# A change to a kernel

A Trainium2 kernel in raw Bass. Each change is traced through the code before it is run; then its result is given, and at the end why.

## The kernel

This version passes the check below. Parts that the changes do not touch are left out, as marked.

~~~python
from contextlib import ExitStack
import numpy as np
import concourse.bass as bass
from concourse import mybir
ALU = mybir.AluOpType
ACT = mybir.ActivationFunctionType
F32 = mybir.dt.float32
F32R = mybir.dt.float32r
BF16 = mybir.dt.bfloat16
U32 = mybir.dt.uint32
I32 = mybir.dt.int32
AX = mybir.AxisListType
ds = bass.ds
P = 128
# ... lines 15 to 17 left out
SCALE = float(HEAD_DIM) ** -0.5
LAYER_DEPTH = 0.5
META = 4
SKIP = 1 << 20
def adaln_block(nc, x_in, w_qkv, b_cols, w_proj, b_proj, gate_col, cam_w0, cam_w1,
                router_t, gu_t, down_t, sh_gu_t, sh_down_t, c_t, w_mod, out):
    B, S, D = x_in.shape
    NE = router_t.shape[1]
    F = down_t.shape[1]
    FS = sh_down_t.shape[0]
    KD = D // P
    TT = S // P
    T = B * S
    NPAIR = B // 2
    NT = (2 * T + NE * (P - 1)) // P
    REGION = T + P
    ROW = D + META
    FH = F // 2
    FT = [(f, min(P, FS - f)) for f in range(0, FS, P)]
    UNR = 3
    assert D == KD * P == 256 and S == TT * P == 256 and NT % UNR == 0 and F <= 256
    with ExitStack() as ctx:
# ... lines 40 to 43 left out
        def sem(name):
            return ctx.enter_context(nc.semaphore(name))
# ... lines 46 to 137 left out
        s_lt_done = sem("lt_done")
        s_both_ready = sem("both_ready")
        s_rank_done = sem("rank_done")
# ... lines 141 to 154 stand in the diff
        s_res_ready = sem("res_ready")
        s_x1b0_in = sem("x1b0_in")
        s_x1b1_in = sem("x1b1_in")
# ... lines 158 to 165 left out
        s_pad_out = sem("pad_out")
# ... lines 167 to 189 left out
        s_y2_in = sem("y2_in")
        s_y3_in = sem("y3_in")
        s_y4_in = sem("y4_in")
# ... lines 193 to 202 stand in the diff
        routed_out = nc.dram_tensor("routed_out", (2 * T, D), F32, kind="Internal").ap()
        ident = sb("ident", [P, P])
        before = sb("before", [P, P], BF16)
# ... lines 206 to 208 left out
        eidx = sb("eidx", [P, NE])
# ... lines 210 to 219 left out
        h2all = sb("h2all", [P, B * TT, ROW])
# ... lines 221 to 225 left out
        pad_u = sb("pad_u", [1, NE], I32)
# ... lines 227 to 238 left out
        with ExitStack() as early:
            def tb(name, shape, dt=F32):
                return early.enter_context(nc.sbuf_tensor(name, shape, dt))
            wmod_s = tb("wmod_s", [P, KD, 6 * D])
            cT = tb("cT", [P, KD, B])
            cS = tb("cS", [P, KD, B])
            stage = tb("stage", [P, 4 * D * KD + KD * NE + KD * 2 * FS + len(FT) * D])
            modS = tb("modS", [B, 6 * D])
            mrow = tb("mrow", [B, 5, D])
            bvrep = tb("bvrep", [P, KD, B])
            gsgn = tb("gsgn", [B, 2, D])
            bprow = tb("bprow", [B, D])
# ... lines 251 to 256 left out
            with nc.Block() as block:
# ... lines 258 to 276 left out
                def _(pool):
# ... lines 278 to 293 left out
                    for t, step in ((eidx, 1), (erow, REGION), (step128, P), (tidx, 1)):
# ... lines 295 to 322 left out
                def _(dve):
                    dve.wait_ge(s_cols_in, 16 * 5)
                    dve.tensor_copy(bvrep[:], cols[:, 2 * KD:3 * KD].unsqueeze(2).to_broadcast([P, KD, B])).then_inc(s_bvrep_ready, 1)
                    dve.wait_ge(s_c_exp, 1)
                    dve.tensor_scalar(cS[:], cS[:], 1.0, None, ALU.add).then_inc(s_c_chain, 1)
# ... lines 328 to 330 left out
                    dve.tensor_tensor(cS[:], cS[:], cT[:], ALU.mult).then_inc(s_silu_c, 1)
                    dve.scalar_tensor_tensor(lw[:, 2:3], lw[:, 1:2], LAYER_DEPTH, lw[:, 0:1],
                                             ALU.mult, ALU.add).then_inc(s_lw_sum, 1)
                    dve.tensor_scalar(cols[:, KD:2 * KD], cols[:, KD:2 * KD], SCALE, None, ALU.mult).then_inc(s_cols_ready, 1)
                    dve.tensor_tensor(cols[:, 3 * KD + 1:3 * KD + 2], cols[:, 3 * KD:3 * KD + 1],
                                      cols[:, 2 * KD:2 * KD + 1], ALU.mult).then_inc(s_cols_ready, 1)
                    dve.wait_ge(s_lw_exp, 1)
                    dve.tensor_scalar(lw[:, 3:4], lw[:, 3:4], 1.0, None, ALU.add).then_inc(s_c_chain, 1)
# ... lines 339 to 342 left out
                    dve.tensor_scalar(q3[:, :, D:2 * D], q3[:, :, D:2 * D], SCALE, None, ALU.mult).then_inc(s_kscaled, 1)
                    dve.wait_ge(s_whi, 1)
                    dve.tensor_tensor(wqkv[1][:, :, 0:D], q3[:, :, 0:D], wqkv[0][:, :, 0:D].bitcast(F32),
                                      ALU.subtract).then_inc(s_wlo, 1)
                    dve.wait_ge(s_kscaled, 1)
                    dve.wait_ge(s_whi, 2)
                    dve.tensor_tensor(wqkv[1][:, :, D:3 * D], q3[:, :, D:3 * D], wqkv[0][:, :, D:3 * D].bitcast(F32),
                                      ALU.subtract).then_inc(s_wlo, 1)
# ... lines 351 to 354 left out
                    for n, g in enumerate((2, 5)):
                        src = modS[:, g * D:(g + 1) * D]
                        dve.tensor_scalar(gsgn[:, n, :], src, 0.0, 2.0, ALU.is_ge, ALU.mult).then_inc(s_guard, 1)
                        dve.scalar_tensor_tensor(mrow[:, 4 * n, :], src, -1.0, src, ALU.mult, ALU.max).then_inc(s_guard, 1)
# ... lines 359 to 362 left out
                    for n in range(2):
                        dve.scalar_tensor_tensor(mrow[:, 4 * n, :], gsgn[:, n, :], 1.0, mrow[:, 4 * n, :],
                                                 ALU.subtract, ALU.mult).then_inc(s_guard, 1)
                    dve.tensor_scalar(mrow[:, 2, :], modS[:, 4 * D:5 * D], 1.0, None, ALU.add).then_inc(s_guard, 1)
# ... lines 367 to 369 left out
                    dve.tensor_tensor(bprow[:], bprow[:], psum[4][0:B, 0:D], ALU.add).then_inc(s_bp_ready, 1)
                    dve.wait_ge(s_bp_ready, 1)
                    dve.tensor_tensor(mrow[:, 1, :], mrow[:, 0, :], bprow[:], ALU.mult).then_inc(s_mrow_ready, 1)
# ... lines 373 to 375 left out
                    dve.tensor_scalar(sacol[:, KD:2 * KD, :], mt[:, KD:2 * KD, :], 1.0, None, ALU.add).then_inc(s_sacol_ready, 1)
                    for n, (name, dst) in enumerate((("proj", wproj), ("rt", wrt), ("sgu", wsgu))):
                        dve.wait_ge(s_whi, 3 + n)
                        dve.tensor_tensor(dst[1][:], staged(name).rearrange("p (k n) -> p k n", k=KD),
                                          dst[0][:].bitcast(F32), ALU.subtract).then_inc(s_wlo, 1)
                    d3 = staged("sd").rearrange("p (k n) -> p k n", k=len(FT))
                    for j, (f, m) in enumerate(FT):
                        dve.wait_ge(s_whi, 6 + j)
                        dve.tensor_tensor(wsd[1][0:m, j, :], d3[0:m, j, :], wsd[0][0:m, j, :].bitcast(F32),
                                          ALU.subtract).then_inc(s_wlo, 1)
# ... lines 386 to 405 left out
        with ExitStack() as attention:
            def tb(name, shape, dt=F32):
                return attention.enter_context(nc.sbuf_tensor(name, shape, dt))
            def two(name, shape, dt=F32):
                return [tb(f"{name}{u}", shape, dt) for u in range(2)]
# ... lines 411 to 537 left out
            def act_copy(act, ready, b, dst, src, done):
                act.wait_ge(ready, b + 1)
                act.activation(dst, src, ACT.Copy).then_inc(done, 1)
# ... lines 541 to 568 left out
            def dve_lo(dve, ready, b, src, hi, lo, done):
                dve.wait_ge(ready, b + 1)
                dve.tensor_tensor(lo, src, hi.bitcast(F32), ALU.subtract).then_inc(done, 1)
            def dve_h(dve, b, u):
# ... lines 573 to 575 left out
                dve.tensor_tensor(hT[u][1][:], ht[u][:], hT[u][0][:].bitcast(F32), ALU.subtract).then_inc(s_h_lo, 1)
# ... lines 577 to 585 left out
            def dve_qp(dve, b, u):
                dve.wait_ge(s_tanh_done, b + 1)
                dve.wait_ge(s_qf_ready, b + 1)
                dve.scalar_tensor_tensor(qf[u][:], th[u][:], lw[:, 3:4], qf[u][:], ALU.mult, ALU.add).then_inc(s_qp_ready, 1)
# ... lines 590 to 612 left out
            def dve_normalise(dve, p, rstd, src, dst, mv, rs, done):
                dve.wait_ge(rstd, 2 * p + 2)
                for u in range(2):
# ... lines 616 to 619 left out
                    last.then_inc(done, 1)
            def pool_xg(pool, b, u):
                pool.wait_ge((s_xr0_in, s_xr1_in)[u], 8 * (b - u + 2))
                pool.wait_ge((s_mb0_in, s_mb1_in)[u], 8 * (b - u + 2))
                pool.tensor_tensor(xr[u][:], xr[u][:], mb[u][:, 1:2, :].to_broadcast([P, TT, D]), ALU.add).then_inc(s_xg_ready, 1)
            def pool_rstd(pool, p, var, mv, rs, rstd):
                pool.wait_ge(var, p + 1)
                pool.tensor_tensor(rs[:], mv[:, :, 1], eps_t[:], ALU.add).then_inc(rstd, 1)
                pool.wait_ge(rstd, 2 * p + 1)
                pool.tensor_tensor(rs[:], rs[:], minus_half[:], ALU.pow).then_inc(rstd, 1)
            def pool_qf(pool, b, u):
                pool.wait_ge(s_qk_lo, b + 1)
                pool.tensor_tensor(qf[u][:], QT[u][0][:, 0, :].bitcast(F32), QT[u][1][:, 0, :].bitcast(F32),
                                   ALU.add).then_inc(s_qf_ready, 1)
            def pool_x1(pool, b, u):
                pool.wait_ge(s_xg_ready, b + 1)
                pool.wait_ge(s_y_ready, b + 1)
                pool.tensor_tensor(xr[u][:], xr[u][:], yb[u][:], ALU.add).then_inc(s_x1_ready, 1)
            def pool_h2(pool, b, u):
# ... lines 639 to 641 left out
                pool.tensor_tensor(h2[u][:], yb[u][:], mb[u][:, 2:3, :].to_broadcast([P, TT, D]), ALU.mult).then_inc(s_h2_chain, 1)
                pool.wait_ge(s_h2_chain, b + 1)
                pool.tensor_tensor(h2[u][:], h2[u][:], mb[u][:, 3:4, :].to_broadcast([P, TT, D]), ALU.add).then_inc(s_h2_ready, 1)
# ... lines 645 to 711 left out
            def act_post(act, p):
                for b, u in pair_of(p):
                    act_copy(act, s_h2t_done, b, h2T[0][:, :, ds(b * S, S)], bank(TR[u]), s_h2_hi)
                for b, u in pair_of(p):
                    act_copy(act, s_lg_done, b, lgall[0:NE, ds(b * S, S)], Sb[u][0:NE, 0:S], s_lg_copied)
# ... lines 717 to 757 left out
            def dve_h2_lo(dve, p):
                for b, u in pair_of(p):
                    dve_lo(dve, s_h2_hi, b, bank(TR[u]), h2T[0][:, :, ds(b * S, S)], h2T[1][:, :, ds(b * S, S)], s_h2_lo)
# ... lines 761 to 774 left out
            def sp_front(sp, p):
                for b, u in pair_of(p):
                    if not (type(p) is int and p == 0):
                        sp.wait_ge(s_xt_done, b - 1)
                    sp.dma_start(xa[u][:], x_in[ds(b, 1)].rearrange("o (t p) d -> p (o t) d", p=P)).then_inc((s_xa0_in, s_xa1_in)[u], 16)
            def sp_mid(sp, p, first):
                for b, u in pair_of(p):
                    if not first:
                        sp.wait_ge(s_h2_ready, b - 1)
                    sp.dma_start(mb[u][:], modrow[ds(b, 1), 0:4 * D].to_broadcast([P, 4 * D]).rearrange("p (j d) -> p j d", d=D)).then_inc((s_mb0_in, s_mb1_in)[u], 16)
                    if not first:
                        sp.wait_ge((s_x1_out0, s_x1_out1)[u], 8 * (b - u))
                    sp.dma_start(xr[u][:], x_in[ds(b, 1)].rearrange("o (t p) d -> p (o t) d", p=P)).then_inc((s_xr0_in, s_xr1_in)[u], 16)
            def sp_store(sp, p):
                for b, u in pair_of(p):
                    sp.wait_ge(s_x1_ready, b + 1)
                    sp.dma_start(x1_dram[ds(b, 1)].rearrange("o (t p) d -> p (o t) d", p=P), xr[u][:]).then_inc((s_x1_out0, s_x1_out1)[u], 16)
            def sp_keep(sp, p):
                for b, u in pair_of(p):
                    sp.wait_ge(s_h2_ready, b + 1)
                    sp.dma_start(h2all[:, ds(b * TT, TT), 0:D], h2[u][:]).then_inc((s_h2c0, s_h2c1)[u], 16)
            with nc.Block() as block:
                @block.sync
                def _(sp):
# ... lines 799 to 801 left out
                    with sp.Fori(1, NPAIR - 1) as p:
# ... lines 803 to 806 left out
                    p = NPAIR - 1
# ... lines 808 to 812 left out
                    for x in (s_x1_out0, s_x1_out1, s_h2c0, s_h2c1):
                        sp.wait_ge(x, 16 * NPAIR)
                @block.gpsimd
                def _(pool):
# ... lines 817 to 820 left out
                    with pool.Fori(1, NPAIR - 1) as p:
                        pool_turn(pool, p, True, True)
                    p = NPAIR - 1
# ... lines 824 to 828 left out
                def _(act):
# ... lines 830 to 834 left out
                    with act.Fori(1, NPAIR - 1) as p:
                        act_turn(act, p, True, True)
                    act_turn(act, NPAIR - 1, True, False)
                    act_post(act, NPAIR - 1)
                @block.vector
                def _(dve):
# ... lines 841 to 847 left out
                    with dve.Fori(1, NPAIR - 1) as p:
                        dve_turn(dve, p, True, True)
                    dve_turn(dve, NPAIR - 1, True, False)
                    p = NPAIR - 1
# ... lines 852 to 855 left out
                def _(pe):
                    pe_front(pe, 0)
                    pe_turn(pe, 0, False, True)
                    with pe.Fori(1, NPAIR - 1) as p:
                        pe_turn(pe, p, True, True)
                    pe_turn(pe, NPAIR - 1, True, False)
                    p = NPAIR - 1
# ... lines 863 to 867 left out
        with ExitStack() as ffn:
            def tb(name, shape, dt=F32):
                return ffn.enter_context(nc.sbuf_tensor(name, shape, dt))
            def ring(name, n, shape, dt=F32):
                return [tb(f"{name}{r}", shape, dt) for r in range(n)]
            def ring_hilo(name, n, shape):
                return [(tb(f"{name}{r}_hi", shape, F32R), tb(f"{name}{r}_lo", shape, F32R)) for r in range(n)]
            W1 = KD * 2 * F
            wgu = (tb("wgu_hi", [P, KD, NE * 2 * F], F32R), tb("wgu_lo", [P, KD, NE * 2 * F], F32R))
            wdn = (tb("wdn_hi", [FH, 2, NE * D], F32R), tb("wdn_lo", [FH, 2, NE * D], F32R))
            wstage = ring("wstage", 2, [P, W1 + 2 * D])
            res = tb("res", [P, B, TT, D])
# ... lines 880 to 885 left out
            xt_in = ring("xt_in", 4, [P, ROW])
            eT = [tuple(h[:, 0, q * S:(q + 1) * S].rearrange("p (k n) -> p k n", k=KD) for h in h2T) for q in range(4)]
            avT = [tuple(h[0:FH, 1, q * S:(q + 1) * S].rearrange("p (k n) -> p k n", k=2) for h in h2T) for q in range(2)]
            sg = [wstage[q][:, 0:F] for q in range(2)]
            av = [wstage[q][:, F:2 * F] for q in range(2)]
            yo = [wstage[q % 2][:, 2 * F + q // 2 * D:2 * F + (q // 2 + 1) * D] for q in range(4)]
# ... lines 892 to 894 left out
            NR = T // P
            NG = NE // 2
            taken = [0]
            def scratch(*shape):
                n = int(np.prod(shape))
                at = B // 2 * TT * D + taken[0]
                taken[0] += n
                flat = res[:].rearrange("p b t d -> p (b t d)")[:, at:at + n]
                names = "abc"[:len(shape)]
                return flat.rearrange(f"p ({' '.join(names)}) -> p {' '.join(names)}", **dict(zip(names, shape)))
            r_sc = scratch(NR, NE)
            r_mx = scratch(NR)
            r_gm = scratch(NR, NG)
            r_gt, r_eq = (lgall[:, i * NR * NE * NE:(i + 1) * NR * NE * NE].rearrange("p (t j i) -> p t j i", j=NE, i=NE)
                          for i in range(2))
            r_grank = scratch(NR, NG)
            r_rank = scratch(NR, NE)
            r_sel = scratch(2, NR, NE)
            r_both = scratch(NR, NE // 2).bitcast(BF16)
            r_pos = scratch(NR, NE)
            r_tmp = scratch(2, NR, NE)
# ... lines 916 to 921 stand in the diff
            r_tiles = scratch(NE)
# ... lines 923 to 929 stand in the diff
                return wstage[r][0:FH, W1:].rearrange("p (j n) -> p j n", j=2)
            def bank2(t, n=256):
                return t[:, 0:2 * n].rearrange("p (a n) -> p a n", a=2)
# ... lines 933 to 935 left out
            LOG = psum[6][:, 0:NR * NE]
            RNK = psum[7][:, 0:NR * NE]
            TOT = psum[7][:, NR * NE:(NR + 1) * NE]
            def pe_logits_t(pe):
                for j in range(NR):
                    last = pe.transpose(LOG[:, j * NE:(j + 1) * NE], lgall[0:NE, j * P:(j + 1) * P], ident[0:NE, 0:NE])
                last.then_inc(s_lt_done, 1)
            def pe_rank(pe):
                pe.wait_ge(s_both_ready, 1)
                pe.matmul(RNK, before[:], r_both.rearrange("p t e -> p (t e)"), start=True, stop=False)
                for j in range(NR - 1):
                    pe.matmul(RNK[:, (j + 1) * NE:].rearrange("p (t e) -> p t e", e=NE), ones[:],
                              r_both[:, j:j + 1, :].to_broadcast([P, NR - 1 - j, NE]), start=False, stop=(j == NR - 2))
                for j in range(NR):
                    last = pe.matmul(TOT, ones[:], r_both[:, j, :], start=(j == 0), stop=(j == NR - 1))
                last.then_inc(s_rank_done, 1)
            def dve_route_scores(dve):
                dve.wait_ge(s_lt_done, 1)
                L = LOG.rearrange("p (t e) -> p t e", e=NE)
                dve.tensor_reduce(r_mx, L, AX.X, ALU.max).then_inc(s_rt_a, 1)
                dve.wait_ge(s_rt_a, 1)
                dve.tensor_tensor(r_sc, L, r_mx.unsqueeze(2).to_broadcast([P, NR, NE]), ALU.subtract).then_inc(s_rt_a, 1)
            def act_route(act):
                act.wait_ge(s_rt_a, 2)
                act.activation(r_sc, r_sc, ACT.Exp).then_inc(s_rt_exp, 1)
            def dve_route_select(dve):
                k = [0]
                def done(ins):
                    ins.then_inc(s_rt_b, 1)
                    k[0] += 1
                    return k[0]
                dve.wait_ge(s_rt_exp, 1)
                n = done(dve.tensor_reduce(r_mx, r_sc, AX.X, ALU.add))
                dve.wait_ge(s_rt_b, n)
                n = done(dve.reciprocal(r_mx, r_mx))
                dve.wait_ge(s_rt_b, n)
                n = done(dve.tensor_tensor(r_sc, r_sc, r_mx.unsqueeze(2).to_broadcast([P, NR, NE]), ALU.mult))
                dve.wait_ge(s_rt_b, n)
                pairs = r_sc.rearrange("p t (g i) -> p t g i", i=2)
                n = done(dve.tensor_tensor(r_gm, pairs[:, :, :, 0], pairs[:, :, :, 1], ALU.max))
                dve.wait_ge(s_rt_b, n)
                def rank(vals, m, out_ap):
                    a = vals[:].unsqueeze(2).to_broadcast([P, NR, m, m])
                    c = vals[:].unsqueeze(3).to_broadcast([P, NR, m, m])
                    dve.tensor_tensor(r_gt[:, :, 0:m, 0:m], a, c, ALU.is_gt)
                    n = done(dve.tensor_tensor(r_eq[:, :, 0:m, 0:m], a, c, ALU.is_equal))
                    dve.wait_ge(s_rt_b, n)
                    n = done(dve.tensor_tensor(r_eq[:, :, 0:m, 0:m], r_eq[:, :, 0:m, 0:m],
                                               lower[:, 0:m, 0:m].unsqueeze(1).to_broadcast([P, NR, m, m]), ALU.mult))
                    dve.wait_ge(s_rt_b, n)
                    n = done(dve.tensor_tensor(r_gt[:, :, 0:m, 0:m], r_gt[:, :, 0:m, 0:m], r_eq[:, :, 0:m, 0:m], ALU.add))
                    dve.wait_ge(s_rt_b, n)
                    n = done(dve.tensor_reduce(out_ap, r_gt[:, :, 0:m, 0:m], AX.X, ALU.add))
                    dve.wait_ge(s_rt_b, n)
                rank(r_gm, NG, r_grank)
                n = done(dve.tensor_scalar(r_gm, r_grank, 2.0, None, ALU.is_lt))
                dve.wait_ge(s_rt_b, n)
                for i in range(2):
# ... lines 994 to 1022 stand in the diff
                dve.wait_ge(s_rt_c, n)
                for i in range(2):
                    last = dve.tensor_tensor(r_tmp[:, i], r_pos, r_sel[:, i], ALU.mult)
                n = done(last)
                dve.wait_ge(s_rt_c, n)
                n = done(dve.tensor_reduce(r_slot, r_tmp, AX.X, ALU.add))
                dve.wait_ge(s_rt_c, n)
                dve.tensor_copy(slot_u[:], r_slot).then_inc(s_slots_ready, 1)
            def dve_tables(dve):
                k = [1]
                def done(ins):
                    ins.then_inc(s_tab, 1)
                    k[0] += 1
                    return k[0]
                dve.wait_ge(s_tab, 1)
                dve.tensor_tensor(r_end, r_cnt.unsqueeze(2).to_broadcast([P, NE, T // P]),
                                  step128[:].unsqueeze(1).to_broadcast([P, NE, T // P]), ALU.is_gt)
                n = done(dve.tensor_tensor(r_last, r_cnt, erow[:], ALU.add))
                dve.wait_ge(s_tab, n)
                dve.tensor_copy(pad_u[:], r_last[0:1, :]).then_inc(s_pad_ready, 1)
                n = done(dve.tensor_reduce(r_tiles, r_end, AX.X, ALU.add))
                dve.wait_ge(s_tab, n)
                n = done(dve.tensor_copy(r_ends, r_tiles))
                dve.wait_ge(s_tab, n)
                for e in range(1, NE):
                    n = done(dve.tensor_tensor(r_ends[:, e:e + 1], r_ends[:, e - 1:e], r_tiles[:, e:e + 1], ALU.add))
                    dve.wait_ge(s_tab, n)
                n = done(dve.tensor_tensor(r_done, r_ends.unsqueeze(1).to_broadcast([P, NT, NE]),
                                           tidx[:].unsqueeze(2).to_broadcast([P, NT, NE]), ALU.is_le))
                dve.wait_ge(s_tab, n)
                n = done(dve.tensor_reduce(r_tab[:, 0, :], r_done, AX.X, ALU.add))
                dve.wait_ge(s_tab, n)
                n = done(dve.tensor_tensor(r_done, r_done, r_tiles.unsqueeze(1).to_broadcast([P, NT, NE]), ALU.mult))
                dve.wait_ge(s_tab, n)
                dve.tensor_scalar(eid_f[:], r_tab[:, 0, :], float(NE - 1), None, ALU.min)
                n = done(dve.tensor_reduce(r_tab[:, 1, :], r_done, AX.X, ALU.add))
                dve.wait_ge(s_tab, n)
                dve.tensor_tensor(r_tab[:, 1, :], tidx[:], r_tab[:, 1, :], ALU.subtract)
                dve.tensor_scalar(r_tab[:, 2, :], eid_f[:], float(REGION), None, ALU.mult)
                n = done(dve.tensor_scalar(r_tab[:, 3, :], r_tab[:, 0, :], float(NE), None, ALU.is_ge))
                dve.wait_ge(s_tab, n)
                n = done(dve.scalar_tensor_tensor(r_tab[:, 2, :], r_tab[:, 1, :], float(P), r_tab[:, 2, :], ALU.mult, ALU.add))
                dve.wait_ge(s_tab, n)
                n = done(dve.tensor_scalar(r_tab[:, 0, :], r_tab[:, 2, :], r_last[:, NE - 1:NE], -1.0, ALU.subtract, ALU.mult))
                dve.wait_ge(s_tab, n)
                n = done(dve.tensor_tensor(r_tab[:, 0, :], r_tab[:, 0, :], r_tab[:, 3, :], ALU.mult))
                dve.wait_ge(s_tab, n)
                n = done(dve.tensor_tensor(r_tab[:, 2, :], r_tab[:, 2, :], r_tab[:, 0, :], ALU.add))
# ... lines 1071 to 1073 left out
            def pool_scatter(pool):
                pool.wait_ge(s_slots_ready, 1)
                for j in range(NR):
                    for i in range(2):
# ... lines 1078 to 1098 stand in the diff
                sp.dma_start(x1b[u][:], x1_dram[ds(b, 1)].rearrange("o (t p) d -> p (o t) d", p=P)).then_inc((s_x1b0_in, s_x1b1_in)[u], 16)
            def pe_shared_up(pe, b, u, first):
                if not first:
                    pe.wait_ge(s_act_mul, len(FT) * (b - 1))
                for j, (f, m) in enumerate(FT):
                    for g in range(2):
                        for k in range(KD):
                            last = mm3(pe, GUb[u][j][0:m, g * S:(g + 1) * S],
                                       parts(wsgu, slice(None), k, slice(g * FS + f, g * FS + f + m)),
                                       parts(h2T, slice(None), k, ds(b * S, S)), k == 0, k == KD - 1)
# ... lines 1109 to 1111 left out
            def act_shared(act, b, u):
# ... lines 1113 to 1116 left out
                for j, (f, m) in enumerate(FT):
                    n = b * len(FT) + j
                    act.wait_ge(s_shgu_done, n + 1)
                    if not (type(n) is int and n < 2):
                        act.wait_ge(s_act_mul, n - 1)
                    act.activation(sact[SJ(u, j)][0:m, :], GUb[u][j][0:m, 0:S], ACT.Silu).then_inc(s_silu_done, 1)
# ... lines 1123 to 1129 stand in the diff
                    dve.tensor_tensor(aT[u][1][0:m, j, :], aact[SJ(u, j)][0:m, :], aT[u][0][0:m, j, :].bitcast(F32),
                                      ALU.subtract).then_inc(s_a_lo, 1)
                for j, (f, m) in enumerate(FT):
                    n = b * len(FT) + j
                    q = SJ(u, j)
                    dve.wait_ge(s_silu_done, n + 1)
                    if not (type(n) is int and n < 2):
                        dve.wait_ge(s_a_lo, n - 1)
# ... lines 1138 to 1144 stand in the diff
                pe.wait_ge(s_a_lo, len(FT) * (b + 1))
                for t in range(TT):
                    for j, (f, m) in enumerate(FT):
                        last = mm3(pe, DN[u][:, t * D:(t + 1) * D],
# ... lines 1149 to 1160 stand in the diff
                sp.wait_ge(s_table_ready, 1)
                row = sp.value_load(tile_u[0:1, 1, ds(t, 1)], min_val=0, max_val=NE * REGION - P)
                if not first:
                    sp.wait_ge(s_pad_out, 16 * NE)
                    sp.wait_ge(s_ea_ready, t - 3)
                sp.dma_start(xt_in[r][:], routed_in[ds(row, P), :]).then_inc(tile_sems[r], 16)
# ... lines 1167 to 1175 left out
            def pe_expert(pe, experts, t, r):
                pe.wait_ge(s_table_ready, 1)
                pe.reg_load(experts[r], tile_u[0:1, 0, ds(t, 1)])
            def expert_of(pe, experts, r):
                return pe.snap(experts[r], min_val=0, max_val=NE - 1)
            def pe_tile_up(pe, experts, t, r):
                e = expert_of(pe, experts, r)
                pe.wait_ge(s_ex_lo, t + 1)
                for k in range(KD):
                    last = mm3(pe, EGU[r % 2][:, 0:2 * F], parts(eT[r], slice(None), k),
                               parts(wgu, slice(None), k, ds(e * (2 * F), 2 * F)), k == 0, k == KD - 1)
# ... lines 1187 to 1192 left out
            def pe_tile_down(pe, experts, t, r):
                e = expert_of(pe, experts, r)
                pe.wait_ge(s_ea_lo, t + 1)
                for j in range(2):
                    last = mm3(pe, EDN[r % 2][:, 0:D], parts(avT[r % 2], slice(None), j),
                               parts(wdn, slice(None), j, ds(e * D, D)), j == 0, j == 1)
# ... lines 1199 to 1202 left out
            def act_tile_silu(act, t, r):
                act.wait_ge(s_egu_done, t + 1)
                act.activation(sg[r % 2], EGU[r % 2][:, 0:F], ACT.Silu).then_inc(s_esilu, 1)
# ... lines 1206 to 1208 left out
            def act_tile_out(act, t, r, first):
                act.wait_ge(s_edn_done, t + 1)
                if not first:
                    act.wait_ge(out_sems[r], 4 * (t - r))
                act.activation(yo[r], EDN[r % 2][:, 0:D], ACT.Copy).then_inc(s_ey_ready, 1)
            def dve_tile_in(dve, t, r):
                dve.wait_ge(s_ex_hi, t + 1)
                dve.tensor_tensor(eT[r][1], bank2(XTb[r % 2], P), eT[r][0].bitcast(F32), ALU.subtract).then_inc(s_ex_lo, 1)
            def dve_tile_meta(dve, t, r):
                q = r % 2
                dve.wait_ge(tile_sems[r], tile_wait(t, r))
                if not (type(t) is int and t < 4):
                    dve.wait_ge(out_sems[r], 4 * (t - r))
                dve.tensor_tensor(second[q][:], xt_in[r][:, D + 2:D + 3], eid_f[:, ds(t, 1)], ALU.not_equal).then_inc(s_esecond, 1)
                dve.wait_ge(s_esecond, t + 1)
                dve.scalar_tensor_tensor(wt[q][:], xt_in[r][:, D + 1:D + 2], second[q][:, 0:1], xt_in[r][:, D:D + 1],
                                         ALU.mult, ALU.add)
                dve.scalar_tensor_tensor(dest[r][:], second[q][:], float(T), xt_in[r][:, D + 3:D + 4],
                                         ALU.mult, ALU.add).then_inc(s_emeta, 1)
            def dve_tile_act(dve, t, r):
# ... lines 1229 to 1231 left out
                dve.scalar_tensor_tensor(av[q], sg[q], wt[q][:, 0:1], EGU[q][:, F:2 * F],
                                         ALU.mult, ALU.mult).then_inc(s_ea_ready, 1)
            def dve_tile_lo(dve, t, r):
                q = r % 2
                dve.wait_ge(s_ea_hi, t + 1)
                dve.tensor_tensor(avT[q][1], bank2(ATb[q], P)[0:FH], avT[q][0].bitcast(F32), ALU.subtract).then_inc(s_ea_lo, 1)
# ... lines 1238 to 1243 left out
            def steps(eng, one):
                for t in range(4):
                    one(t, t, t >= 1, True, True)
                with eng.Fori(1, (NT - 3) // 4) as i:
# ... lines 1248 to 1252 left out
            y_all = (h2all[:, :, 0:D].rearrange("p (b t) d -> p b t d", t=TT),
# ... lines 1254 to 1259 left out
            def final(eng, b, fin):
                eng.wait_ge(y_sems[b], 32)
                eng.tensor_tensor(y_all[0][:, b], y_all[0][:, b], y_all[1][:, b], ALU.add).then_inc(fin, 1)
                eng.wait_ge(fin, fin_count(b, 1))
                eng.tensor_tensor(y_all[0][:, b], y_all[0][:, b], gball[:, b].to_broadcast([P, TT, D]), ALU.mult).then_inc(fin, 1)
                eng.wait_ge(fin, fin_count(b, 2))
                eng.tensor_tensor(res[:, b], res[:, b], y_all[0][:, b], ALU.add).then_inc(fin, 1)
            with nc.Block() as block:
# ... lines 1268 to 1281 stand in the diff
                    with sp.Fori(1, (NT - 3) // 4) as i:
                        for v in range(4):
                            sp_tile(sp, 4 * i + v, v, False)
# ... lines 1285 to 1291 left out
                    for b in range(B):
                        sp.wait_ge(s_fin_pool if on_pool(b) else s_fin_dve, fin_count(b, 3))
                        sp.dma_start(out[b].rearrange("(t p) d -> p t d", p=P), res[:, b]).then_inc(s_stored, 16)
# ... lines 1295 to 1310 stand in the diff
                        if on_pool(b):
                            final(pool, b, s_fin_pool)
                @block.scalar
# ... lines 1314 to 1325 stand in the diff
                        if ahead:
                            act_tile_in(act, t + 3, (r + 3) % 4)
                        act_tile_act(act, t, r)
                        if back:
                            act_tile_out(act, t - 1, (r - 1) % 4, type(t) is int and t < 5)
# ... lines 1331 to 1333 left out
                    act_tile_in(act, 2, 2)
                    steps(act, one)
                    act_tile_out(act, LASTT, LASTT % 4, False)
# ... lines 1337 to 1356 stand in the diff
                            dve_tile_act(dve, t + 1, (r + 1) % 4)
                        if ahead:
                            dve_tile_in(dve, t + 3, (r + 3) % 4)
# ... lines 1360 to 1369 left out
                @block.tensor
                def _(pe):
                    experts = [pe.alloc_register(f"expert{q}") for q in range(4)]
# ... lines 1373 to 1380 stand in the diff
                    with pe.Fori(1, NPAIR - 1) as p:
                        for u in range(2):
                            pe_shared_up(pe, 2 * p + 1 + u, 1 - u, False)
# ... lines 1384 to 1387 left out
                    def one(t, r, back, up, ahead):
                        if up:
                            pe_tile_up(pe, experts, t + 1, (r + 1) % 4)
                        if not (type(t) is int and t >= NT - 2):
                            pe_expert(pe, experts, t + 2, (r + 2) % 4)
                        if ahead:
                            pe_tile_in(pe, t + 3, (r + 3) % 4)
# ... lines 1395 to 1401 stand in the diff
                    for t in range(2):
                        pe_expert(pe, experts, t, t)
                    pe_tile_up(pe, experts, 0, 0)
# ... lines 1405 to 1438 left out
~~~

## The check

Each version is built for the chip and then run in the instruction-level simulator with its race detector on. The run must end, and the outputs must be finite and agree with the reference within bounds. A version can fail by a data race, a semaphore race, a deadlock, NaN or inf, wrong values, a read of memory that it has not written, or a refusal by the build. The simulator fills memory that was never written with NaN and refuses most reads of bytes that still belong to an earlier tile.

## Change 1, to the kernel above

~~~diff
--- before.py
+++ after.py
@@ -141,14 +141,14 @@
         s_rt_a = sem("rt_a")
         s_rt_exp = sem("rt_exp")
         s_rt_b = sem("rt_b")
-        s_sel_ready = sem("sel_ready")
         s_rt_c = sem("rt_c")
         s_tab = sem("tab")
         s_slots_ready = sem("slots_ready")
         s_pad_ready = sem("pad_ready")
         s_table_ready = sem("table_ready")
         s_scattered = sem("scattered")
-        s_est_free = sem("est_free")
+        s_split_pool = sem("split_pool")
+        s_split_dve = sem("split_dve")
         s_est0_in = sem("est0_in")
         s_est1_in = sem("est1_in")
         s_ew_hi = sem("ew_hi")
@@ -193,10 +193,10 @@
         s_y5_in = sem("y5_in")
         s_y6_in = sem("y6_in")
         s_y7_in = sem("y7_in")
+        s_pad_written = sem("pad_written")
         s_fin_pool = sem("fin_pool")
         s_fin_dve = sem("fin_dve")
         s_stored = sem("stored")
-        s_pad_written = sem("pad_written")
         modrow = nc.dram_tensor("modrow", (B, 5 * D), F32, kind="Internal").ap()
         x1_dram = nc.dram_tensor("x1_dram", (B, S, D), F32, kind="Internal").ap()
         routed_in = nc.dram_tensor("routed_in", (NE * REGION, ROW), F32, kind="Internal").ap()
@@ -916,6 +916,7 @@
             r_slot = scratch(2, NR)
             slot_u = tb("slot_u", [P, 2, NR], U32)
             r_w = scratch(2, NR)
+            r_at = scratch(2, NR)
             r_cnt = scratch(NE)
             r_last = scratch(NE)
             r_end = scratch(NE, T // P)
@@ -923,7 +924,7 @@
             r_ends = scratch(NE)
             r_done = scratch(NT, NE)
             r_tab = scratch(4, NT)
-            pad = h2all[:, 0, :]
+            pad = tb("pad", [P, ROW])
             def gu_stage(r):
                 return wstage[r][:, 0:W1].rearrange("p (k n) -> p k n", k=KD)
             def dn_stage(r):
@@ -994,29 +995,34 @@
                     last = dve.tensor_tensor(pairs[:, :, :, i], pairs[:, :, :, i], r_gm, ALU.mult)
                 n = done(last)
                 dve.wait_ge(s_rt_b, n)
-                rank(r_sc, NE, r_rank)
-                dve.tensor_scalar(r_both, r_rank, 2.0, None, ALU.is_lt).then_inc(s_both_ready, 1)
-                dve.tensor_scalar(r_sel[:, 0], r_rank, 0.0, None, ALU.is_equal)
-                dve.tensor_scalar(r_sel[:, 1], r_rank, 1.0, None, ALU.is_equal).then_inc(s_sel_ready, 1)
+                first = [r_sc, r_pos]
+                for c in range(2):
+                    n = done(dve.tensor_reduce(r_w[:, c], first[c], AX.X, ALU.max))
+                    dve.wait_ge(s_rt_b, n)
+                    n = done(dve.tensor_tensor(r_rank, first[c], r_w[:, c].unsqueeze(2).to_broadcast([P, NR, NE]), ALU.is_equal))
+                    dve.wait_ge(s_rt_b, n)
+                    n = done(dve.scalar_tensor_tensor(r_rank, r_rank, -float(NE), eidx[:].unsqueeze(1).to_broadcast([P, NR, NE]),
+                                                      ALU.mult, ALU.add))
+                    dve.wait_ge(s_rt_b, n)
+                    n = done(dve.tensor_reduce(r_at[:, c], r_rank, AX.X, ALU.min))
+                    dve.wait_ge(s_rt_b, n)
+                    n = done(dve.tensor_tensor(r_sel[:, c], r_rank, r_at[:, c].unsqueeze(2).to_broadcast([P, NR, NE]), ALU.is_equal))
+                    dve.wait_ge(s_rt_b, n)
+                    if c == 0:
+                        n = done(dve.scalar_tensor_tensor(r_pos, r_sel[:, 0], -2.0, r_sc, ALU.mult, ALU.add))
+                        dve.wait_ge(s_rt_b, n)
+                dve.tensor_tensor(r_both, r_sel[:, 0], r_sel[:, 1], ALU.add).then_inc(s_both_ready, 1)
             def dve_route_slots(dve):
                 k = [0]
                 def done(ins):
                     ins.then_inc(s_rt_c, 1)
                     k[0] += 1
                     return k[0]
-                dve.wait_ge(s_sel_ready, 1)
-                for i in range(2):
-                    dve.tensor_tensor(r_tmp[:, i], r_sc, r_sel[:, i], ALU.mult)
+                dve.tensor_copy(h2all[:, :, D], r_w[:, 0, :])
+                dve.tensor_tensor(h2all[:, :, D + 1], r_w[:, 1, :], r_w[:, 0, :], ALU.subtract)
+                dve.tensor_scalar(h2all[:, :, D + 2], r_at[:, 0], float(NE), None, ALU.add)
                 dve.tensor_copy(h2all[:, :, D + 3], token_id[:])
-                n = done(dve.tensor_tensor(r_pos, r_sel[:, 0], eidx[:].unsqueeze(1).to_broadcast([P, NR, NE]), ALU.mult))
-                dve.wait_ge(s_rt_c, n)
-                dve.tensor_reduce(h2all[:, :, D + 2], r_pos, AX.X, ALU.add)
-                n = done(dve.tensor_reduce(r_w, r_tmp, AX.X, ALU.add))
-                dve.wait_ge(s_rt_c, n)
-                dve.tensor_copy(h2all[:, :, D], r_w[:, 0, :])
-                n = done(dve.tensor_tensor(h2all[:, :, D + 1], r_w[:, 1, :], r_w[:, 0, :], ALU.subtract))
                 dve.wait_ge(s_rank_done, 1)
-                dve.wait_ge(s_rt_c, n)
                 rk = RNK.rearrange("p (t e) -> p t e", e=NE)
                 dve.tensor_copy(r_cnt, TOT).then_inc(s_tab, 1)
                 n = done(dve.tensor_tensor(r_pos, rk, erow[:].unsqueeze(1).to_broadcast([P, NR, NE]), ALU.add))
@@ -1078,21 +1084,28 @@
                         pool.indirect_dma_start(
                             out=routed_in, out_offset=bass.IndirectOffsetOnAxis(slot_u[:, i, j:j + 1], 0),
                             in_=h2all[:, j, :], in_offset=None).then_inc(s_scattered, 16)
-            def sp_weights(sp, e, r, first):
-                if not first:
-                    sp.wait_ge(s_est_free, e - 1)
+            def sp_weights(sp, e, r):
+                if 2 <= e < 2 + NEP:
+                    sp.wait_ge(s_split_pool, e - 1)
+                elif e >= 2 + NEP:
+                    sp.wait_ge(s_split_dve, e - 1 - NEP)
                 sp.dma_start(gu_stage(r), gu_t[:, ds(e, 1), :].rearrange("(k p) o n -> p k (o n)", p=P)).then_inc((s_est0_in, s_est1_in)[r], 16)
                 sp.dma_start(dn_stage(r), down_t[ds(e, 1)].rearrange("o (j p) n -> p (o j) n", p=FH)).then_inc((s_est0_in, s_est1_in)[r], 16)
             def act_weights(act, e, r):
                 act.wait_ge((s_est0_in, s_est1_in)[r], 16 * (e - r) + 32)
                 act.activation(wgu[0][:, :, ds(e * (2 * F), 2 * F)], gu_stage(r), ACT.Copy)
                 act.activation(wdn[0][:, :, ds(e * D, D)], dn_stage(r), ACT.Copy).then_inc(s_ew_hi, 1)
-            def dve_weights(dve, e, r):
-                dve.wait_ge(s_ew_hi, e + 1)
-                dve.tensor_tensor(wgu[1][:, :, ds(e * (2 * F), 2 * F)], gu_stage(r),
-                                  wgu[0][:, :, ds(e * (2 * F), 2 * F)].bitcast(F32), ALU.subtract)
-                dve.tensor_tensor(wdn[1][:, :, ds(e * D, D)], dn_stage(r),
-                                  wdn[0][:, :, ds(e * D, D)].bitcast(F32), ALU.subtract).then_inc(s_est_free, 1)
+            NEP = 3
+            def lo_gu(eng, e, r):
+                eng.wait_ge(s_ew_hi, e + 1)
+                return eng.tensor_tensor(wgu[1][:, :, ds(e * (2 * F), 2 * F)], gu_stage(r),
+                                         wgu[0][:, :, ds(e * (2 * F), 2 * F)].bitcast(F32), ALU.subtract)
+            def lo_dn(eng, e, r):
+                return eng.tensor_tensor(wdn[1][:, :, ds(e * D, D)], dn_stage(r),
+                                         wdn[0][:, :, ds(e * D, D)].bitcast(F32), ALU.subtract)
+            def pool_weights(pool, e, r):
+                lo_gu(pool, e, r)
+                lo_dn(pool, e, r).then_inc(s_split_pool, 1)
             def sp_shared(sp, b, u, first):
                 if not first:
                     sp.wait_ge(s_res_ready, b - 1)
@@ -1123,7 +1136,7 @@
                     if j:
                         hi(j - 1)
                 hi(len(FT) - 1)
-            def dve_shared(dve, b, u):
+            def dve_shared(dve, b, u, weights=False, out=None):
                 def lo(j):
                     f, m = FT[j]
                     dve.wait_ge(s_a_hi, b * len(FT) + j + 1)
@@ -1138,7 +1151,15 @@
                     dve.tensor_tensor(aact[q][0:m, :], sact[q][0:m, :], GUb[u][j][0:m, S:2 * S], ALU.mult).then_inc(s_act_mul, 1)
                     if j:
                         lo(j - 1)
+                if weights:
+                    lo_gu(dve, b, u)
                 lo(len(FT) - 1)
+                if out is not None:
+                    dve_shared_scale(dve, b - 1, 1 - u)
+                if weights:
+                    lo_dn(dve, b, u).then_inc(s_split_dve, 1)
+                if out is not None:
+                    dve_shared_add(dve, b - 1, 1 - u)
             def pe_shared_down(pe, b, u, first):
                 if not first:
                     pe.wait_ge(s_og_ready, b - 1)
@@ -1149,12 +1170,13 @@
                                    parts(aT[u], slice(0, m), j, slice(t * P, (t + 1) * P)),
                                    parts(wsd, slice(0, m), j), j == 0, j == len(FT) - 1)
                 last.then_inc(s_shdn_done, 1)
-            def dve_shared_out(dve, b, u):
+            def dve_shared_scale(dve, b, u):
                 dve.wait_ge(s_shdn_done, b + 1)
                 dve.wait_ge(s_gb_in, 16)
                 dve.wait_ge((s_x1b0_in, s_x1b1_in)[u], 8 * (b - u + 2))
                 dve.tensor_tensor(og[u][:], bank2(DN[u]), gball[:, ds(b, 1)].rearrange("p b o d -> p (b o) d").to_broadcast([P, TT, D]),
                                   ALU.mult).then_inc(s_og_ready, 1)
+            def dve_shared_add(dve, b, u):
                 dve.wait_ge(s_og_ready, b + 1)
                 dve.tensor_tensor(res[:, ds(b, 1)].rearrange("p o t d -> p (o t) d"), og[u][:], x1b[u][:], ALU.add).then_inc(s_res_ready, 1)
             def sp_tile(sp, t, r, first):
@@ -1268,14 +1290,22 @@
                 @block.sync
                 def _(sp):
                     for b in range(2):
-                        sp_weights(sp, b, b, True)
+                        sp_weights(sp, b, b)
                         sp_shared(sp, b, b, True)
                     sp.wait_ge(s_both_ready, 1)
                     sp.dma_start(gball, modrow[:, 4 * D:5 * D].unsqueeze(0).to_broadcast([P, B, D]).unsqueeze(2)).then_inc(s_gb_in, 16)
-                    with sp.Fori(1, NPAIR) as p:
-                        for u in range(2):
-                            sp_weights(sp, 2 * p + u, u, False)
-                            sp_shared(sp, 2 * p + u, u, False)
+                    for b in range(2, B - 2):
+                        sp_weights(sp, b, b % 2)
+                        sp_shared(sp, b, b % 2, False)
+                    sp.wait_ge(s_pad_written, 2)
+                    sp.wait_ge(s_pad_ready, 1)
+                    for e in range(NE):
+                        row = sp.value_load(pad_u[0:1, e:e + 1], min_val=0, max_val=NE * REGION - P)
+                        sp.dma_start(routed_in[ds(row, P), :], pad[:]).then_inc(s_pad_out, 16)
+                    for u in range(2):
+                        sp_weights(sp, B - 2 + u, u)
+                        sp_shared(sp, B - 2 + u, u, False)
+                    sp.wait_ge(s_scattered, 32 * NR)
                     sp.wait_ge(s_pad_out, 16 * NE)
                     for t in range(4):
                         sp_tile(sp, t, t, True)
@@ -1295,16 +1325,12 @@
                     sp.wait_ge(s_stored, 16 * B)
                 @block.gpsimd
                 def _(pool):
-                    pool_scatter(pool)
-                    pool.wait_ge(s_scattered, 32 * NR)
-                    pool.memset(pad, 0.0).then_inc(s_pad_written, 1)
+                    pool.memset(pad[:], 0.0).then_inc(s_pad_written, 1)
                     pool.wait_ge(s_pad_written, 1)
                     pool.memset(pad[:, D + META - 1:D + META], float(SKIP)).then_inc(s_pad_written, 1)
-                    pool.wait_ge(s_pad_written, 2)
-                    pool.wait_ge(s_pad_ready, 1)
-                    for e in range(NE):
-                        row = pool.value_load(pad_u[0:1, e:e + 1], min_val=0, max_val=NE * REGION - P)
-                        pool.dma_start(routed_in[ds(row, P), :], pad).then_inc(s_pad_out, 16)
+                    for e in range(NEP):
+                        pool_weights(pool, e, e % 2)
+                    pool_scatter(pool)
                     for t in range(NT):
                         pool_tile(pool, t, t % 4)
                     for b in range(B):
@@ -1314,12 +1340,12 @@
                 def _(act):
                     act_route(act)
                     for u in range(2):
+                        act_weights(act, u, u)
                         act_shared(act, u, u)
-                        act_weights(act, u, u)
                     with act.Fori(1, NPAIR) as p:
                         for u in range(2):
+                            act_weights(act, 2 * p + u, u)
                             act_shared(act, 2 * p + u, u)
-                            act_weights(act, 2 * p + u, u)
                     def one(t, r, back, up, ahead):
                         if up:
                             act_tile_silu(act, t + 1, (r + 1) % 4)
@@ -1337,20 +1363,16 @@
                 @block.vector
                 def _(dve):
                     dve_route_scores(dve)
+                    dve_route_select(dve)
                     dve_shared(dve, 0, 0)
-                    dve_route_select(dve)
-                    dve_weights(dve, 0, 0)
                     dve_route_slots(dve)
+                    for b in (1, 2):
+                        dve_shared(dve, b, b % 2, False, True)
                     dve_tables(dve)
-                    with dve.Fori(0, NPAIR - 1) as p:
-                        for u in range(2):
-                            dve_shared(dve, 2 * p + 1 + u, 1 - u)
-                            dve_weights(dve, 2 * p + 1 + u, 1 - u)
-                            dve_shared_out(dve, 2 * p + u, u)
-                    dve_shared(dve, B - 1, 1)
-                    dve_weights(dve, B - 1, 1)
-                    dve_shared_out(dve, B - 2, 0)
-                    dve_shared_out(dve, B - 1, 1)
+                    for b in range(3, B):
+                        dve_shared(dve, b, b % 2, True, True)
+                    dve_shared_scale(dve, B - 1, 1)
+                    dve_shared_add(dve, B - 1, 1)
                     def one(t, r, back, up, ahead):
                         if up:
                             dve_tile_meta(dve, t + 1, (r + 1) % 4)
@@ -1373,8 +1395,8 @@
                     pe_logits_t(pe)
                     pe_shared_up(pe, 0, 0, True)
                     pe_shared_up(pe, 1, 1, True)
+                    pe_rank(pe)
                     pe_shared_down(pe, 0, 0, True)
-                    pe_rank(pe)
                     pe_shared_up(pe, 2, 0, False)
                     pe.wait_ge(s_slots_ready, 1)
                     pe_shared_down(pe, 1, 1, True)
@@ -1395,7 +1417,8 @@
                         pe_tile_act(pe, t, r)
                         if back:
                             pe_tile_down(pe, experts, t - 1, (r - 1) % 4)
-                    pe.wait_ge(s_est_free, NE)
+                    pe.wait_ge(s_split_pool, NEP)
+                    pe.wait_ge(s_split_dve, NE - NEP)
                     pe.wait_ge(s_og_ready, B)
                     for t in range(2):
                         pe_tile_in(pe, t, t)
~~~

### Trace

1. Hunks in order.
   - Semaphores: `s_sel_ready` and `s_est_free` go; `s_split_pool` and `s_split_dve` come; `s_pad_written` moves.
   - Scratch: `r_at = scratch(2, NR)` is added. `pad` becomes its own `[P, ROW]` tile instead of `h2all[:, 0, :]`.
   - Selection: the second `rank` becomes two rounds of max, equal, index and min, over `r_w`, `r_rank`, `r_at`, `r_sel`, `r_pos`. The meta columns of `h2all` come from these.
   - Weights: the lo split goes to Pool for e<3 and to DVE for e>=3.
   - `dve_shared` takes in the weight split and the previous output, itself cut into scale and add.
   - SP: loops unrolled, and SP now issues the pad stores.
   - Pool: memsets, three splits, then scatter.
   - ACT: `act_weights` before `act_shared`. DVE: reordered. PE: `pe_rank` before `pe_shared_down(0)`, and new final waits.

2. Sizes. `s_y7_in` and the SP loop up to `B - 2 + u` fit B=8, with T=2048 and NR=16. The weights run over b and must fill NE, so NE=8; NT=(4096+1016)//128=39. Scratch elements: 128+16+64+64+128+256+64+128+256 = 1104 through `r_tmp`, then slot 32, w 32, at 32, cnt 8, last 8, end 128, tiles 8, ends 8, done 312, tab 156 = 1828. The upper half of `res` holds 4·2·256 = 2048, so `r_at` fits. `pad` adds 1040 bytes per partition; the other ffn tiles are partly left out, so the SBUF total cannot be formed.

3. Does the new selection give the same experts? Equal entries become `eidx - 8` (-8..-1) and the others stay `eidx` (0..7). The min is the lowest index among ties, as `lower` gave before. `r_sel[:, c]` compares with that unique value, so it is one-hot. For c=1, `r_pos` is the score, less 2 at the first choice; scores are softmax values times a 0/1 mask, so the first choice goes negative and cannot win again. `r_w[:, 1]` is the second score. `r_at[:, 0] + NE` is the first index. These are the old meta values.

4. Are reads after writes waited for in that loop? Each of the five operations has `done` and `dve.wait_ge(s_rt_b, n)`, and so does the `r_pos` update. `r_both` reads both `r_sel` halves after the wait on the second. It is 0/1, exact in bf16. All operands are SBUF.
   - `eidx` is filled by Pool in the early section. `r_w` and `r_at` are complete before `dve_route_slots`.
   - The four `h2all` meta writes carry no increment of their own, but `s_slots_ready` sits on a much later DVE instruction; the Trainium skill's TensorE page calls DVE strict FIFO, and several waited operations stand between.
   - `n` there is the `r_pos` addition, count 1, which the next wait uses.

5. Weight slots. SP, e=2: `s_split_pool >= 1` (e=0 split). e=3: 2. e=4: 3 (e=2). e=5: `s_split_dve >= 1` (e=3). e=6: 2 (e=4). e=7: 3 (e=5). Each names the split that used the same slot two before. The split itself waited `s_ew_hi >= e + 1`, which stands on ACT's second copy, so ACT's reads of the stage are covered. The increment is on `lo_dn`, after `lo_gu` on the same engine.
   - On Pool, could `lo_gu` lag on some core? The GPSIMD page has each core take its share of N+1 after its share of N, and completion needs all eight, so completion of `lo_dn` covers it.
   - Neither Pool operation touches PSUM. Pool's three and DVE's five increments meet PE's final 3 and `NE - NEP` = 5.
   - `sg`, `av` and `yo` lie in `wstage`, but their first writers follow PE's tile matmuls, which follow those waits.

6. Deadlock, from the start. ACT: route, then `act_weights(0)`, whose load SP issues without a wait. DVE: scores, select (needs ACT's exp), then shared(0). PE: up0, up1, rank on `s_both_ready`, down0 on `s_a_lo >= 2`, if `len(FT)` is 2. DVE slots needs `s_rank_done`, already issued ahead of down0. PE then up2 (`s_act_mul >= len(FT)`) and down1 after `s_slots_ready`.
   - DVE shared(1): scale(0) needs down0, gball and x1b0; add(0) gives `s_res_ready` 1, so SP shared(2) goes.
   - ACT weights(2) needs SP weights(2), hence Pool's e=0 split, which needs only `s_ew_hi` 1. Pool does not scatter until its three splits, and e=2 needs nothing from the scatter.
   - DVE shared(2) needs up2; scale(1) needs down1, which does not depend on it. Then tables give `s_pad_ready`.

7. Middle trip, b=5. ACT weights(5) needs SP weights(5), hence `s_split_dve` 1 from shared(3). That needs ew_hi 4 and down2, which PE issues after up3 by the printed loop header (the down line inside is left out). SP shared(5) needs `s_res_ready` 4 from shared(4), which uses x1b of b=3, long issued. The pad stores then wait for `s_pad_ready`, given before shared(3), so SP is not held.
   - Last: SP weights(7) needs split 3 from shared(5); SP shared(7) needs res 6 from shared(6); scale(7) needs that load. SP waits for `s_scattered` only afterwards, and Pool needs nothing later. No cycle.

8. Scratch lifetime. add(0) and add(1) write `res` below b=4, so tables may follow them. add(4), the first to hit scratch, is inside shared(5), after `dve_tables` on the same queue. PE's reads of `r_both` ended by `s_rank_done`, which DVE waited for in slots.

9. PSUM. `RNK` and `TOT` are psum[7]. Could down0 now overwrite them before DVE reads? The lines naming `DN` are left out. Formerly down0 ran before rank and its output was read by DVE after rank's result, so a shared bank would have destroyed it; `DN[0]` is not there. down1 still waits `s_slots_ready`, after both reads of psum[7]. If `DN[0]` is psum[6], `LOG` was read by DVE before its `s_a_lo` increments.

10. Pad stores against the scatter. Formerly `pool.wait_ge(s_scattered, 32 * NR)` preceded them; now the SP stores and Pool's indirect stores into `routed_in` are unordered. Do bytes meet? Scatter for e fills `erow` .. `erow + cnt - 1`; the pad starts at `r_last = cnt + erow` and takes 128 rows. cnt<=2048, so it ends at most at row 2175 of a region of 2176. The row sets are disjoint. A detector taking the whole tensor for an indirect store could still object, though the 32 scatters themselves already run unwaited over that tensor. The data of `pad` is ready by `s_pad_written` 2, and `h2all` is no longer overwritten.

11. Removed waits. Tile reads need scatter and pad: SP waits `s_scattered` 512 and `s_pad_out` 128 before its first `sp_tile`. Pool no longer waits for its own scatter; the later `h2all` loads for the final sum are in left-out lines, and their data comes after the tile phase SP gates. `pad_u` was written by DVE before `s_pad_ready`, which SP waits for before `value_load`.

12. The forecast is a pass. The riskiest new access is the pad store beside the scatter, closed by `r_last = cnt + erow` and `REGION = T + P`, which keep rows apart; a conservative detector (B) is the main residue, then SBUF space for `pad` (H).

Verdict before the run: it passes the check (chance of passing: 74 in 100).

### Result

The version passed the check.

## Why change 1 passed

A near version failed with a semaphore race:

~~~text
SemaphoreRace: DVE (I-3228) increments semaphore 204:est_free from 3 to 4 and is not ordered after SP (I-4735)'s wait for it >= 3, which can be met by Pool (I-2477) (incremented it to 3) and also by this update: on hardware the wait may pass after either.
~~~

From that version to this one (the hunks that bear on the fault; 2 others are left out):

~~~diff
--- before.py
+++ after.py
@@ -148,5 +148,6 @@
         s_table_ready = sem("table_ready")
         s_scattered = sem("scattered")
-        s_est_free = sem("est_free")
+        s_split_pool = sem("split_pool")
+        s_split_dve = sem("split_dve")
         s_est0_in = sem("est0_in")
         s_est1_in = sem("est1_in")
@@ -1084,7 +1085,9 @@
                             out=routed_in, out_offset=bass.IndirectOffsetOnAxis(slot_u[:, i, j:j + 1], 0),
                             in_=h2all[:, j, :], in_offset=None).then_inc(s_scattered, 16)
-            def sp_weights(sp, e, r, first):
-                if not first:
-                    sp.wait_ge(s_est_free, e - 1)
+            def sp_weights(sp, e, r):
+                if 2 <= e < 2 + NEP:
+                    sp.wait_ge(s_split_pool, e - 1)
+                elif e >= 2 + NEP:
+                    sp.wait_ge(s_split_dve, e - 1 - NEP)
                 sp.dma_start(gu_stage(r), gu_t[:, ds(e, 1), :].rearrange("(k p) o n -> p k (o n)", p=P)).then_inc((s_est0_in, s_est1_in)[r], 16)
                 sp.dma_start(dn_stage(r), down_t[ds(e, 1)].rearrange("o (j p) n -> p (o j) n", p=FH)).then_inc((s_est0_in, s_est1_in)[r], 16)
@@ -1100,8 +1103,8 @@
             def lo_dn(eng, e, r):
                 return eng.tensor_tensor(wdn[1][:, :, ds(e * D, D)], dn_stage(r),
-                                         wdn[0][:, :, ds(e * D, D)].bitcast(F32), ALU.subtract).then_inc(s_est_free, 1)
+                                         wdn[0][:, :, ds(e * D, D)].bitcast(F32), ALU.subtract)
             def pool_weights(pool, e, r):
                 lo_gu(pool, e, r)
-                lo_dn(pool, e, r)
+                lo_dn(pool, e, r).then_inc(s_split_pool, 1)
             def sp_shared(sp, b, u, first):
                 if not first:
@@ -1155,5 +1158,5 @@
                     dve_shared_scale(dve, b - 1, 1 - u)
                 if weights:
-                    lo_dn(dve, b, u)
+                    lo_dn(dve, b, u).then_inc(s_split_dve, 1)
                 if out is not None:
                     dve_shared_add(dve, b - 1, 1 - u)
@@ -1416,5 +1418,6 @@
                         if back:
                             pe_tile_down(pe, experts, t - 1, (r - 1) % 4)
-                    pe.wait_ge(s_est_free, NE)
+                    pe.wait_ge(s_split_pool, NEP)
+                    pe.wait_ge(s_split_dve, NE - NEP)
                     pe.wait_ge(s_og_ready, B)
                     for t in range(2):
~~~

The easiest place to break was the reuse of a `wstage` half after a split that now runs on two engines.

In the near version Pool and DVE both incremented `s_est_free`, and SP waited with `sp.wait_ge(s_est_free, e - 1)`. The wait for 3 belongs to e=4: it should mean that Pool's split of e=2 has finished with `wstage[0]`. DVE's first split, e=3, waits for `s_ew_hi` 4, which shows that ACT has copied e=2 and e=3, not that Pool has finished e=2. So Pool's two earlier increments plus DVE's first can also make 3. That is what the message names: Pool (I-2477) incremented to 3, DVE (I-3228) could meet the same wait. SP could then reload the stage while Pool still reads it.

Here `s_split_pool` and `s_split_dve` have one producer each. For e=2, 3, 4 SP waits for Pool counts 1, 2, 3; for e=5, 6, 7 for DVE counts 1, 2, 3, so every wait names the split of e-2. PE waits for 3 and 5 separately. The rule comes from the message: a wait that one increment is meant to meet must not also be satisfiable by another engine's increment that is ordered neither after the wait nor after the increments that the wait counts.

On a chip. No chip run of this version is shown, and a pass in the simulator leaves that open.

The trace in hindsight. The forecast was right. Step 5 decided it: it matched every SP wait to the split two before and PE's final counts to 3 and 5. It did not say that one shared counter would let DVE's e=3 increment stand in for Pool's e=2, and the last step ranked another access as riskiest. The scratch sum 1828, `NT` 39, 512 and 128 recount correctly. Step 6's "`s_a_lo >= 2`" takes `len(FT)` as 2, though `FS` is not printed; `len(FT)` is 3 in this kernel. Steps 2, 7, 9 and 11 lean partly on left-out lines. The pass settles, for the simulator, the doubts over `pad` space and over the pad stores beside the scatter.

To carry over. When work that one engine counted on a semaphore is divided between two engines, check for each wait on it whether an increment from the other engine can reach the same value first; a semaphore per producer keeps each count tied to one split.
